# A change to a kernel

A Trainium2 kernel in raw Bass. Each change is traced through the code before it is run; then its result is given, and at the end why.

## The inputs

From the reference program:

~~~python
kernel_name = 'mk_metaformer_d1_conv_nchw256_r4_e2d788'
_drawn_inputs = setup_inputs
def setup_inputs(seed: int=0):
    np.random.seed(seed)
    _w = jnp.asarray
    def _rec_inputs():
        import jax
        import jax.numpy as jnp
        _gk = jax.random.key(seed)
        x = -0.000125 + 0.9999 * jax.random.normal(jax.random.fold_in(_gk, 1), (32, 64, 16, 16), jnp.float32)
        return x
    x = _rec_inputs()
    def _L0_conv_setup():
        import jax, jax.numpy as jnp
        import numpy as np
        _E2M1_GRID = np.array([0.0, 0.5, 1.0, 1.5, 2.0, 3.0, 4.0, 6.0], dtype=np.float32)
        _E2M1_MIDS = np.array([0.25, 0.75, 1.25, 1.75, 2.5, 3.5, 5.0], dtype=np.float32)
        _BLOCK = 16
        def fake_quant_nvfp4(t):
            shape = t.shape
            v = t.reshape(-1, _BLOCK)
            amax = jnp.max(jnp.abs(v), axis=-1, keepdims=True)
            exp = jnp.ceil(jnp.log2(jnp.maximum(amax, jnp.float32(1e-30)) / 6.0))
            scale = jnp.where(amax > 0, jnp.exp2(exp), jnp.float32(1.0))
            u = v / scale
            a = jnp.abs(u)
            grid = jnp.asarray(_E2M1_GRID, dtype=t.dtype)
            mids = jnp.asarray(_E2M1_MIDS, dtype=t.dtype)
            idx = jnp.digitize(a, mids)
            q = jnp.sign(u) * grid[idx]
            return (q * scale).reshape(shape)
        key = jax.random.key(seed)
        kx, kw = jax.random.split(key)
        x = jax.random.normal(kx, (32, 64, 16, 16), dtype=jnp.float32)
        w = jax.random.normal(kw, (64, 64, 3, 3), dtype=jnp.float32) * 0.05
        return {'x': x, 'w': w}
    _L0_conv_all = _L0_conv_setup()
    _L0_conv_in = {k: v for k, v in _L0_conv_all.items() if k in ('w',)}
    del _L0_conv_all
    def _L0_ffn_setup():
        import jax, jax.numpy as jnp
        import numpy as np
        B, T, D, H, E = (16, 1024, 64, 128, 8)
        key = jax.random.key(seed)
        ks = jax.random.split(key, 5)
        x = jax.random.normal(ks[0], (B, T, D), dtype=jnp.float32)
        gate_w = jax.random.normal(ks[1], (D, E), dtype=jnp.float32) * 0.02
        gate_b = jnp.zeros((E,), dtype=jnp.float32)
        W1 = jax.random.normal(ks[2], (E, D, H), dtype=jnp.float32) * 0.02
        b1 = jnp.zeros((E, H), dtype=jnp.float32)
        W2 = jax.random.normal(ks[3], (E, H, D), dtype=jnp.float32) * 0.02
        b2 = jnp.zeros((E, D), dtype=jnp.float32)
        return {'x': x, 'gate_w': gate_w, 'gate_b': gate_b, 'W1': W1, 'b1': b1, 'W2': W2, 'b2': b2}
    _L0_ffn_all = _L0_ffn_setup()
    _L0_ffn_in = {k: v for k, v in _L0_ffn_all.items() if k in ('gate_w', 'gate_b', 'W1', 'b1', 'W2', 'b2')}
    del _L0_ffn_all
    return {'x': x, 'L0_conv_w': _L0_conv_in['w'], 'L0_ffn_gate_w': _L0_ffn_in['gate_w'], 'L0_ffn_gate_b': _L0_ffn_in['gate_b'], 'L0_ffn_W1': _L0_ffn_in['W1'], 'L0_ffn_b1': _L0_ffn_in['b1'], 'L0_ffn_W2': _L0_ffn_in['W2'], 'L0_ffn_b2': _L0_ffn_in['b2']}
def setup_inputs(seed=0):
    import zlib
    import numpy as np
    out = dict(_drawn_inputs(seed))
    spreads = {'L0_ffn_gate_b': (0.0, 0.666), 'L0_ffn_b1': (0.0, 0.8), 'L0_ffn_b2': (0.0, 0.592)}
    factors = {'L0_ffn_gate_w': 5.115, 'L0_ffn_W1': 8.0, 'L0_ffn_W2': 8.0}
    for name, (base, spread) in spreads.items():
        noise = np.random.default_rng([zlib.crc32(name.encode()), seed]).standard_normal(out[name].shape)
        drawn = base * np.exp(spread * noise) if base else spread * noise
        out[name] = jnp.asarray(drawn.astype(out[name].dtype))
    for name, factor in factors.items():
        out[name] = (out[name] * factor).astype(out[name].dtype)
    return out
~~~

## The kernel

This version passes the check below. Parts that the changes do not touch are left out, as marked.

~~~python
import concourse.bass as bass
from concourse import mybir
from contextlib import ExitStack
IMAGES, CH, SIDE = 32, 64, 16
PIX = SIDE * SIDE
EXPERTS, HIDDEN = 8, 128
TAPS = 9
PAIRS = IMAGES // 2
NCH = 8
COLS = PAIRS * PIX
W = COLS // NCH
TILES = W // 128
GROUPS = 2 * TILES
CTOK = GROUPS * 128
BLK = 16
PAD = SIDE + 2
HALF_IN = CH // 2
# ... lines 18 to 25 stand in the diff
SIGN_BIT = -0x80000000
ABS_MASK = 0x7FFFFFFF
MAGIC = 1.5 * 2.0 ** 22
ONE_BITS_2 = 0x7F000000
BELOW_4_3 = 1.33333325386047363281
AMAX_FLOOR = 1e-30
WSCALE = 2.0 ** 13
E2M1_MIDS = (5.0, 3.5, 2.5, 1.75, 1.25, 0.75, 0.25)
def program(nc, x, conv_w, gate_w, gate_b, W1, b1, W2, b2, out):
    fp32, fp16, bf16 = mybir.dt.float32, mybir.dt.float16, mybir.dt.bfloat16
    i32, u32 = mybir.dt.int32, mybir.dt.uint32
    ALU, ACT, AX = mybir.AluOpType, mybir.ActivationFunctionType, mybir.AxisListType
    ds = bass.ds
    x_d = x.rearrange("(q r) c h w -> (r c) q (h w)", r=2)
    out_d = out.rearrange("(q r) c h w -> (r c) q (h w)", r=2)
# ... lines 41 to 46 stand in the diff
        def sb(name, shape, dt=fp32):
            return ctx.enter_context(nc.sbuf_tensor(name, shape, dt))
        def sem(name):
            return ctx.enter_context(nc.semaphore(name))
# ... lines 51 to 57 stand in the diff
        xT = sb("xT", [128, NCH * CTOK], fp16)
        ssum = sb("ssum", [128, NCH, GROUPS])
# ... lines 60 to 70 left out
        sel2 = sb("sel2", [128, GROUPS, EXPERTS])
        sel = sb("sel", [128, GROUPS, EXPERTS])
# ... lines 73 to 82 stand in the diff
        stack_id = sb("stack_id", [128, CH], bf16)
        iota_i = sb("iota_i", [128, GROUPS, EXPERTS], i32)
        iota_e = sb("iota_e", [128, GROUPS, EXPERTS])
        eps1 = sb("eps1", [128, 1])
# ... lines 87 to 93 stand in the diff
        w_amax = sb("w_amax", [128, EXPERTS + 1])
        w_gmax = sb("w_gmax", [128, EXPERTS + 1])
        w_pow = sb("w_pow", [128, EXPERTS + 1])
# ... lines 97 to 105 stand in the diff
        CWN = HALF_IN * TAPS
        cw_u, cw_a, cw_n, cw_m = (scratch[:, 2 * NW + k * CWN:2 * NW + (k + 1) * CWN] for k in range(4))
        cw_steps = scratch[:, 2 * NW + 4 * CWN:2 * NW + 11 * CWN].rearrange("p (k n) -> p k n", k=7)
        BLKS = W // BLK
        amax, bscale = (scratch[:, (6 + k) * NW:(6 + k) * NW + NCH * BLKS].rearrange("p (c b) -> p c b", c=NCH)
# ... lines 111 to 114 left out
        cw_scale = sb("cw_scale", [128, WBLK])
# ... lines 116 to 128 stand in the diff
        border_zero = sem("border_zero")
        w_amax_ready = sem("w_amax_ready")
        w_gmax_ready = sem("w_gmax_ready")
        w_inv_ready = sem("w_inv_ready")
# ... lines 133 to 138 left out
        cw_level_ready = sem("cw_level_ready")
# ... lines 140 to 147 stand in the diff
        ss1 = sem("ss1")
        std1 = sem("std1")
# ... lines 150 to 155 stand in the diff
        exponent_ready = sem("exponent_ready")
        magic_ready = sem("magic_ready")
# ... lines 158 to 164 stand in the diff
        std2 = sem("std2")
        rstd2 = sem("rstd2")
        xn2_ready = sem("xn2_ready")
        xh_ready = sem("xh_ready")
# ... lines 169 to 172 left out
        z_ready = sem("z_ready")
        exp_ready = sem("exp_ready")
# ... lines 175 to 190 stand in the diff
            held = []
            for k, (_, v) in enumerate(waits):
                if not isinstance(v, int):
                    if (eng.engine, k) not in turn:
                        turn[eng.engine, k] = eng.alloc_register(f"count{k}")
                    eng.reg_mov(turn[eng.engine, k], v)
                    v = turn[eng.engine, k]
                held.append(v)
            eng.wait_ge(const_ready, 5)
            for (s, _), v in zip(waits, held):
                eng.wait_ge(s, v)
        def bank(b, n=W):
            return ps[:, ds(b * W, n)]
# ... lines 204 to 206 left out
        def _(sp):
# ... lines 208 to 240 stand in the diff
            def link(ins):
                count[0] += 1
                ins.then_inc(pool_link, 1)
                pool.wait_ge(pool_link, count[0])
# ... lines 245 to 250 left out
            pool.affine_select(out=center[:, :], in_=center[:, :], fill=1.0 - 1.0 / CH, **diag).then_inc(const_ready, 1)
            pool.affine_select(out=identf[:, :], in_=identf[:, :], fill=1.0, **diag).then_inc(const_ready, 1)
# ... lines 253 to 256 left out
            pool.affine_select(out=stack_id[:, :], in_=stack_id[:, :], fill=1.0, compare_op=ALU.not_equal,
                               base=-CH, pattern=[[-1, CH]], channel_multiplier=1).then_inc(const_ready, 1)
            pool.memset(eps1[:, :], LN1_EPS)
            pool.memset(eps2[:, :], LN2_EPS)
            link(pool.iota(iota_i[:, :, :], pattern=[[0, GROUPS], [1, EXPERTS]], base=0, channel_multiplier=0))
# ... lines 262 to 267 stand in the diff
            link(last)
            pool.wait_ge(w_amax_ready, 1)
            pool.partition_all_reduce(w_gmax[:, :], w_amax[:, :], 128, bass.bass_isa.ReduceOp.max).then_inc(w_gmax_ready, 1)
            link(pool.tensor_tensor(cw_steps[:, 0:3, :], cw_steps[:, 0:3, :], cw_steps[:, 3:6, :], ALU.add))
# ... lines 272 to 278 stand in the diff
                               w_inv[:, 0:EXPERTS].unsqueeze(2).to_broadcast([128, EXPERTS, HIDDEN]), ALU.mult)
            pool.tensor_tensor(w_sc[:, NW:NW + EXPERTS], w_raw[:, NW:NW + EXPERTS],
# ... lines 281 to 319 stand in the diff
            def deviation(c, summed, eps, ready):
                act.wait_ge(summed, c + 1)
                act.activation(std[:, ds(c, 1), :], ssum[:, ds(c, 1), :], ACT.Sqrt, bias=eps[:, 0:1],
                               scale=1.0 / CH).then_inc(ready, 1)
# ... lines 324 to 326 left out
            with act.Fori(1, NCH) as c:
# ... lines 328 to 337 stand in the diff
                lanes = slice(r * CH, (r + 1) * CH)
# ... lines 339 to 344 stand in the diff
                               xn[:, ds(c * W, W)].rearrange("p (t r c) -> p t r c", r=2, c=CH), ACT.Copy).then_inc(xh_ready, 1)
            def take_xT(c):
                act.wait_ge(hlT_ready, c + 1)
                act.activation(xT[:, ds(c * CTOK, CTOK)], ps[:, :].bitcast(fp16)[:, ds(c * CTOK, CTOK)], ACT.Copy).then_inc(xT_ready, 1)
            def exponential(c):
                act.wait_ge(z_ready, c + 1)
                act.activation(ex[:, ds(c, 1), :, :], ex[:, ds(c, 1), :, :], ACT.Exp).then_inc(exp_ready, 1)
            for step in range(NCH + 6):
# ... lines 353 to 358 left out
                if 0 <= step - 5 < NCH:
# ... lines 360 to 385 stand in the diff
            base = [0]
            def link(ins, stand=False):
                count[0] += 1
                ins.then_inc(dve_link, 1)
                if stand:
# ... lines 391 to 403 stand in the diff
            link(dve.tensor_reduce(cw_max[:, :], blocks(cw), AX.X, ALU.max, apply_absolute_value=True))
            link(dve.tensor_scalar(cw_max[:, :], cw_max[:, :], AMAX_FLOOR, BELOW_4_3, ALU.max, ALU.mult))
# ... lines 406 to 408 left out
            link(dve.tensor_scalar(cw_inv[:, :], cw_inv[:, :], 4.0, None, ALU.mult))
            link(dve.tensor_tensor(blocks(cw_u), blocks(cw), wide(cw_inv), ALU.mult))
# ... lines 411 to 423 stand in the diff
                dve.wait_ge(squared, c + 1)
                dve.tensor_reduce(ssum[:, ds(c, 1), :].rearrange("p z g -> p (z g)"),
                                  by_group(work[:, ds(c * W, W)]), AX.X, ALU.add).then_inc(summed, 1)
            def invert(c, deviations, inverted):
                dve.wait_ge(deviations, c + 1)
                dve.reciprocal(rstd[:, ds(c, 1), :], std[:, ds(c, 1), :]).then_inc(inverted, 1)
            def normalise(c, inverted, ready):
                dve.wait_ge(inverted, c + 1)
                dve.tensor_tensor(by_group(xn[:, ds(c * W, W)]), by_group(bank(c)), wide_groups(rstd, c),
                                  ALU.mult).then_inc(ready, 1)
            def layernorm(squared, summed, deviations, inverted, ready):
                reduce_squares(0, squared, summed)
# ... lines 436 to 455 stand in the diff
            dve.wait_ge(cwx_zero, 1)
            for half in range(2):
                lanes = slice(half * CH, (half + 1) * CH)
                for r in range(2):
# ... lines 460 to 471 stand in the diff
                dve.tensor_scalar(amax[:, ds(c, 1), :], amax[:, ds(c, 1), :], AMAX_FLOOR, BELOW_4_3 * 2.0 ** 20,
                                  ALU.max, ALU.mult).then_inc(block_bound, 1)
            def block_magics(c):
                dve.wait_ge(block_bound, c + 1)
                dve.tensor_scalar(bscale[:, ds(c, 1), :].bitcast(i32), amax[:, ds(c, 1), :].bitcast(i32), EXP_MASK, MANT_TOP,
                                  ALU.bitwise_and, ALU.bitwise_or).then_inc(block_magic, 1)
            def magics(c):
                dve.wait_ge(block_magic, c + 1)
                dve.wait_ge(exponent_ready, c + 1)
                m = blk(xn[:, ds(c * W, W)])
                dve.scalar_tensor_tensor(m, m, MAGIC, bscale[:, ds(c, 1), :].rearrange("p z b -> p (z b)").unsqueeze(2).to_broadcast([128, BLKS, BLK]),
# ... lines 483 to 489 stand in the diff
            block_magics(0)
# ... lines 491 to 501 left out
            bias(NCH - 2)
# ... lines 503 to 512 stand in the diff
                dve.wait_ge(logits_done, c + 1)
                l = logit[:, ds(c, 1), :, :].rearrange("p z g e -> p (z g) e")
# ... lines 515 to 519 left out
                dve.tensor_tensor(ex[:, ds(c, 1), :, :].rearrange("p z g e -> p (z g) e"), l,
                                  m.unsqueeze(2).to_broadcast([128, GROUPS, EXPERTS]), ALU.subtract).then_inc(z_ready, 1)
            for c in range(3):
                shifted_logits(c)
            def route_copy(c):
                link(dve.tensor_copy(lcur[:, :, :], logit[:, ds(c, 1), :, :].rearrange("p z g e -> p (z g) e")), stand=True)
            def route_max(groups):
                for g in groups:
                    last = dve.max(top[:, g, :], lcur[:, g, :])
                link(last, stand=True)
            def route_index(groups):
                for g in groups:
                    last = dve.max_index(topi[:, g, :], top[:, g, :], lcur[:, g, :])
                link(last)
# ... lines 534 to 536 left out
            def route_sum(c):
                dve.wait_ge(exp_ready, c + 1)
                dve.tensor_reduce(esum[:, :], ex_of(c), AX.X, ALU.add)
            def route_select():
                dve.tensor_tensor(sel1[:, :, :], iota_e[:, :, :], wide_e(topi[:, :, 0:1]), ALU.is_equal)
                link(dve.tensor_tensor(sel2[:, :, :], iota_e[:, :, :], wide_e(topi[:, :, 1:2]), ALU.is_equal))
            def route_gates(c):
                dve.reciprocal(rsum[:, :], esum[:, :])
                link(dve.tensor_tensor(sel[:, :, :], sel1[:, :, :], sel2[:, :, :], ALU.add))
                link(dve.tensor_tensor(picked[:, :, :], ex_of(c), sel[:, :, :], ALU.mult))
                if not (isinstance(c, int) and c == 0):
# ... lines 548 to 584 stand in the diff
            route_index(range(GROUPS))
            shifted_logits(4)
            route_sum(0)
            route_select()
# ... lines 589 to 607 stand in the diff
            def center_chunk(c, src, done):
                for t in range(TILES):
                    col = c * W + t * 128
                    last = pe.matmul(ps[:, col:col + 128], src[:, col:col + 128], center[:, :], start=True, stop=True)
                last.then_inc(done, 1)
# ... lines 613 to 615 left out
            for c in range(NCH):
                if c == NCH - 2:
                    pe.wait_ge(xn1_ready, NCH)
                    pe.wait_ge(cwx_ready, 1)
                    for k in range(TAPS):
                        last = pe.matmul(ps[:, CWT + k * CH:CWT + (k + 1) * CH],
# ... lines 622 to 631 stand in the diff
                    last = pe.transpose(ps[:, col:col + 128], xn[:, col:col + 128], identf[:, :])
                last.then_inc(xnT_ready, 1)
            with pe.Fori(0, NCH) as c:
                pe.wait_ge(q_ready, c + 1)
                for k in range(TAPS):
                    last = pe.matmul(bank(c), cw_bd[:, k, :, :].rearrange("p r o -> p (r o)"),
                                     qpad[:, ds(2 * c, 2), k // 3:k // 3 + SIDE, k % 3:k % 3 + SIDE],
# ... lines 639 to 645 stand in the diff
                for g in range(GROUPS):
                    col = c * CTOK + g * 128
                    last = pe.transpose(ps[:, :].bitcast(fp16)[:, col:col + 128],
                                        hl[:, c, g, :, :].rearrange("p z c -> p (z c)"), identh[:, :])
                last.then_inc(hlT_ready, 1)
            def logits(c):
# ... lines 652 to 657 left out
                last.then_inc(logits_done, 1)
# ... lines 659 to 662 left out
                    logits(c - 2)
# ... lines 664 to 721 stand in the diff
    import numpy as np
# ... lines 723 to 735 left out
~~~

## The check

Each version is built for the chip and then run in the instruction-level simulator with its race detector on. The run must end, and the outputs must be finite and agree with the reference within bounds. A version can fail by a data race, a semaphore race, a deadlock, NaN or inf, wrong values, a read of memory that it has not written, or a refusal by the build. The simulator fills memory that was never written with NaN and refuses most reads of bytes that still belong to an earlier tile.

## Change 1, to the kernel above

~~~diff
--- before.py
+++ after.py
@@ -18,8 +18,7 @@
 WBLK = HALF_IN * TAPS // BLK
 LN1_EPS, LN2_EPS = 1e-6, 1e-5
 UNITS = EXPERTS
-P_RING = 4
-H_PAIR = [0, 1, 2, 0, 1, 2, 0, 1]
+H_RING = 4
 G2_LAG = 2
 EXP_MASK = 0x7F800000
 MANT_TOP = 0x00400000
@@ -41,6 +40,7 @@
     cw_d = conv_w.rearrange("o (f i) a b -> f o (i a b)", f=2)
     W1_d = W1.rearrange("e d h -> d e h")
     W2_d = W2.rearrange("e h d -> h e d")
+    rows = nc.dram_tensor("gate_rows", [NCH, EXPERTS * GROUPS, 128], mybir.dt.float32, kind="Internal").ap()
     row_of = lambda v: v.rearrange("(a n) -> a n", a=1)
     ctx = ExitStack()
     with ctx:
@@ -51,7 +51,7 @@
         x_sb = sb("x_sb", [128, COLS])
         x2 = sb("x2", [128, COLS])
         work = sb("work", [128, COLS])
-        p_sb = work[:, :].rearrange("p (k n) -> p k n", k=P_RING)
+        h_sb = work[:, :].rearrange("p (k n) -> p k n", k=H_RING)
         xn = sb("xn", [128, COLS])
         qpad = sb("qpad", [128, PAIRS, PAD, PAD], bf16)
         hl = sb("hl", [128, NCH, GROUPS, 2, CH], fp16)
@@ -73,10 +73,8 @@
         picked = sb("picked", [128, GROUPS, EXPERTS])
         gate = sb("gate", [128, EXPERTS, GROUPS])
         gateT = sb("gateT", [EXPERTS * GROUPS, 128])
-        gate8 = sb("gate8", [128, CTOK])
-        grow = sb("grow", [1, EXPERTS * CTOK])
-        gbc = sb("gbc", [128, EXPERTS, CTOK])
-        o_sb = sb("o_sb", [128, 2, W])
+        gbc = sb("gbc", [128, 2, EXPERTS, W])
+        y_sb = sb("y_sb", [128, H_RING, W])
         center = sb("center", [128, 128])
         identf = sb("identf", [128, 128])
         identh = sb("identh", [128, 128], fp16)
@@ -87,7 +85,7 @@
         eps2 = sb("eps2", [128, 1])
         NW = EXPERTS * HIDDEN
         w_raw = sb("w_raw", [128, NW + EXPERTS])
-        scratch = gbc[:, :, :].rearrange("p e n -> p (e n)")
+        scratch = gbc[:, :, :, :].rearrange("p s e n -> p (s e n)")
         w_sc = scratch[:, 0:NW + EXPERTS]
         w_hi = sb("w_hi", [128, NW + EXPERTS], fp16)
         w_lo = sb("w_lo", [128, NW + EXPERTS], fp16)
@@ -97,9 +95,9 @@
         w_inv = sb("w_inv", [128, EXPERTS + 1])
         w_back = sb("w_back", [128, EXPERTS + 1])
         w2_sb = sb("w2_sb", [128, EXPERTS, CH])
-        b1_raw = sb("b1_raw", [EXPERTS, HIDDEN])
-        b1_sb = sb("b1_sb", [128, EXPERTS])
-        b2_sb = sb("b2_sb", [128, CH])
+        bias_raw = sb("bias_raw", [EXPERTS, HIDDEN + 2 * CH])
+        bias_sb = sb("bias_sb", [128, 2 * EXPERTS])
+        b1_sb, b2_sb = bias_sb[:, 0:EXPERTS], bias_sb[:, EXPERTS:2 * EXPERTS]
         gb_row = sb("gb_row", [1, EXPERTS])
         gb_sb = sb("gb_sb", [128, EXPERTS])
         cw = sb("cw", [128, HALF_IN * TAPS])
@@ -116,13 +114,12 @@
         cw_x = sb("cw_x", [128, TAPS, 2, 2, HALF_IN], bf16)
         cw_bd = sb("cw_bd", [128, TAPS, 2, CH], bf16)
         ps = ctx.enter_context(nc.psum_tensor("ps", [128, 8 * W], fp32))
-        ACC, SPARE = 6, 7
+        Y, SPARE = 4, 6
         CWT = (NCH - 2) * W
-        B1T = NCH * W - 128
+        BT = NCH * W - 128
         x_in = [sem(f"x_in{c}") for c in range(NCH)]
         w_in = sem("w_in")
         cw_in = sem("cw_in")
-        w2_in = sem("w2_in")
         b_in = sem("b_in")
         const_ready = sem("const_ready")
         pool_link = sem("pool_link")
@@ -140,8 +137,8 @@
         cwx_ready = sem("cwx_ready")
         cwT_ready = sem("cwT_ready")
         cwbd_ready = sem("cwbd_ready")
-        b1T_ready = sem("b1T_ready")
-        b1_ready = sem("b1_ready")
+        bT_ready = sem("bT_ready")
+        bias_ready = sem("bias_ready")
         dve_link = sem("dve_link")
         cent1 = sem("cent1")
         sq1 = sem("sq1")
@@ -150,6 +147,7 @@
         rstd1 = sem("rstd1")
         xn1_ready = sem("xn1_ready")
         xnT_ready = sem("xnT_ready")
+        v_ready = sem("v_ready")
         block_max = sem("block_max")
         block_bound = sem("block_bound")
         block_magic = sem("block_magic")
@@ -158,7 +156,9 @@
         biased_ready = sem("biased_ready")
         q_ready = sem("q_ready")
         conv_done = sem("conv_done")
+        conv_taken = sem("conv_taken")
         x2_ready = sem("x2_ready")
+        x2_last = sem("x2_last")
         cent2 = sem("cent2")
         sq2 = sem("sq2")
         ss2 = sem("ss2")
@@ -175,16 +175,14 @@
         gate_ready = sem("gate_ready")
         gateT_done = sem("gateT_done")
         gateT_ready = sem("gateT_ready")
-        gate8_zero = sem("gate8_zero")
-        grow_in = sem("grow_in")
-        gate8_in = sem("gate8_in")
-        gbc_ready = sem("gbc_ready")
+        rows_out = sem("rows_out")
+        gbc_in = [[sem(f"gbc_in{s}{h}") for h in range(2)] for s in range(2)]
         g1_done = sem("g1_done")
         gelu_done = sem("gelu_done")
-        p_ready = sem("p_ready")
         g2_done = sem("g2_done")
-        o_ready = sem("o_ready")
-        o_stored = [sem("o_stored0"), sem("o_stored1")]
+        weighted = sem("weighted")
+        added = sem("added")
+        out_stored = sem("out_stored")
         block = ctx.enter_context(nc.Block())
         turn = {}
         def wait_alone(eng, *waits):
@@ -208,33 +206,42 @@
             for c in range(NCH):
                 sp.dma_start(x_sb[:, c * W:(c + 1) * W].rearrange("p (q n) -> p q n", n=PIX),
                              x_d[:, 2 * c:2 * c + 2, :]).then_inc(x_in[c], 16)
-            def gate_rows(c):
-                wait_alone(sp, (gateT_ready, c + 1))
-                if not (isinstance(c, int) and c == 0):
-                    wait_alone(sp, (gbc_ready, UNITS * c))
-                sp.dma_start(grow[0:1, :], gateT[:, :]).then_inc(grow_in, 16)
-                if not (isinstance(c, int) and c == 0):
-                    wait_alone(sp, (g2_done, UNITS * (c - 1) + 1))
-                sp.dma_start(gate8[0:EXPERTS, :], gateT[:, :]).then_inc(gate8_in, 16)
-            def store(c, slot):
-                wait_alone(sp, (o_ready, c + 1))
-                sp.dma_start(out_d[:, ds(2 * c, 2), :],
-                             o_sb[:, slot, :].rearrange("p (q n) -> p q n", n=PIX)).then_inc(o_stored[slot], 16)
-            sp.dma_start(b1_raw[:, :], b1).then_inc(b_in, 16)
+            for half in range(2):
+                sp.dma_start(w_raw[half * CH:(half + 1) * CH, 0:NW].rearrange("p (e h) -> p e h", e=EXPERTS),
+                             W1_d).then_inc(w_in, 16)
+                sp.dma_start(w_raw[half * CH:(half + 1) * CH, NW:NW + EXPERTS], gate_w).then_inc(w_in, 16)
+            sp.dma_start(bias_raw[:, 0:HIDDEN], b1).then_inc(b_in, 16)
+            for r in range(2):
+                sp.dma_start(bias_raw[:, HIDDEN + r * CH:HIDDEN + (r + 1) * CH], b2).then_inc(b_in, 16)
             sp.dma_start(gb_row[0:1, :], row_of(gate_b)).then_inc(b_in, 16)
             sp.dma_start(w2_sb[:, :, :], W2_d).then_inc(b_in, 16)
-            sp.wait_ge(gate8_zero, 2)
-            sp.dma_start(b2_sb[0:EXPERTS, :], b2).then_inc(b_in, 16)
-            gate_rows(0)
-            gate_rows(1)
+            def spread_gates(c, slot):
+                wait_alone(sp, (gateT_ready, c + 1))
+                sp.dma_start(rows[ds(c, 1), :, :].rearrange("z k n -> (z k) n"), gateT[:, :]).then_inc(rows_out, 16)
+                if isinstance(c, int) and c < 2:
+                    wait_alone(sp, (rows_out, 16 * (c + 1)))
+                else:
+                    wait_alone(sp, (rows_out, 16 * (c + 1)), (weighted, UNITS * (c - 1)))
+                for h in range(2):
+                    experts = slice(h * EXPERTS // 2, (h + 1) * EXPERTS // 2)
+                    for r in range(2):
+                        row = rows[ds(c, 1), :, :].rearrange("z (e r t) n -> (z r) e (t n)", e=EXPERTS, r=2)
+                        sp.dma_start(gbc[r * CH:(r + 1) * CH, slot, experts, :],
+                                     row[r, experts, :].partition_broadcast(CH)).then_inc(gbc_in[slot][h], 16)
+            def store(c):
+                wait_alone(sp, (added, UNITS * (c + 1)))
+                sp.dma_start(out_d[:, ds(2 * c, 2), :],
+                             x2[:, ds(c * W, W)].rearrange("p (q n) -> p q n", n=PIX)).then_inc(out_stored, 16)
+            spread_gates(0, 0)
+            spread_gates(1, 1)
             with sp.Fori(0, (NCH - 2) // 2) as i:
                 for s in range(2):
-                    store(2 * i + s, s)
-                    gate_rows(2 * i + s + 2)
-            store(NCH - 2, 0)
-            store(NCH - 1, 1)
-            for s in range(2):
-                sp.wait_ge(o_stored[s], 16 * (NCH // 2))
+                    spread_gates(2 * i + s + 2, s)
+                    store(2 * i + s)
+            store(NCH - 2)
+            store(NCH - 1)
+            sp.wait_ge(out_stored, 16 * NCH)
+            sp.wait_ge(rows_out, 16 * NCH)
         @block.gpsimd
         def _(pool):
             count = [0]
@@ -262,6 +269,7 @@
             pool.tensor_copy(iota_e[:, :, :], iota_i[:, :, :]).then_inc(const_ready, 1)
             pool.memset(cw_bd[:, :, :, :].rearrange("p a b c -> p (a b c)").bitcast(fp32), 0.0)
             pool.memset(cw_x[:, :, :, :, :].rearrange("p a b c d -> p (a b c d)").bitcast(fp32), 0.0).then_inc(cwx_zero, 1)
+            pool.memset(qpad[:, :, :, :].rearrange("p a b c -> p (a b c)").bitcast(fp32), 0.0).then_inc(border_zero, 1)
             pool.wait_ge(cw_abs_ready, 1)
             for k, (mid, step) in enumerate(zip(E2M1_MIDS, (4.0, 2.0, 2.0, 1.0, 1.0, 1.0, 1.0))):
                 last = pool.tensor_scalar(cw_steps[:, k, :], cw_a[:, :], mid, step, ALU.is_ge, ALU.mult)
@@ -272,7 +280,6 @@
             link(pool.tensor_tensor(cw_steps[:, 0, :], cw_steps[:, 0, :], cw_steps[:, 1, :], ALU.add))
             link(pool.tensor_tensor(cw_steps[:, 2, :], cw_steps[:, 2, :], cw_steps[:, 6, :], ALU.add))
             pool.tensor_tensor(cw_m[:, :], cw_steps[:, 0, :], cw_steps[:, 2, :], ALU.add).then_inc(cw_level_ready, 1)
-            pool.memset(qpad[:, :, :, :].rearrange("p a b c -> p (a b c)").bitcast(fp32), 0.0).then_inc(border_zero, 1)
             pool.wait_ge(w_inv_ready, 1)
             pool.tensor_tensor(w_sc[:, 0:NW].rearrange("p (e h) -> p e h", e=EXPERTS),
                                w_raw[:, 0:NW].rearrange("p (e h) -> p e h", e=EXPERTS),
@@ -281,39 +288,47 @@
                                w_inv[:, EXPERTS:EXPERTS + 1].to_broadcast([128, EXPERTS]), ALU.mult).then_inc(w_sc_ready, 1)
             pool.wait_ge(w_hi_ready, 1)
             pool.tensor_tensor(w_lo[:, :], w_sc[:, :], w_hi[:, :], ALU.subtract).then_inc(w_lo_ready, 1)
-            pool.wait_ge(b_in, 64)
+            pool.wait_ge(b_in, 80)
             pool.partition_broadcast(gb_sb[:, :], gb_row[0:1, :], 128).then_inc(gb_ready, 1)
             pool.wait_ge(border_zero, 1)
-            with pool.Fori(0, NCH) as c:
-                pool.wait_ge(biased_ready, c + 1)
+            def quantised(c):
+                wait_alone(pool, (biased_ready, c + 1))
                 pool.tensor_tensor(qpad[:, ds(2 * c, 2), 1:SIDE + 1, 1:SIDE + 1],
                                    work[:, ds(c * W, W)].rearrange("p (q h w) -> p q h w", q=2, h=SIDE),
                                    xn[:, ds(c * W, W)].rearrange("p (q h w) -> p q h w", q=2, h=SIDE),
                                    ALU.subtract).then_inc(q_ready, 1)
+            def residual(c):
+                wait_alone(pool, (conv_taken, c + 1))
+                pool.tensor_tensor(x2[:, ds(c * W, W)], x2[:, ds(c * W, W)], x_sb[:, ds(c * W, W)], ALU.add).then_inc(x2_ready, 1)
+            quantised(0)
+            quantised(1)
+            with pool.Fori(2, NCH) as c:
+                quantised(c)
+                residual(c - 2)
+            residual(NCH - 2)
             with pool.Fori(0, NCH) as c:
-                pool.wait_ge(xh_ready, c + 1)
+                wait_alone(pool, (xh_ready, c + 1))
                 pool.tensor_tensor(hl[:, ds(c, 1), :, 1, :].rearrange("p z (r t) c -> p (z t) r c", r=2),
                                    xn[:, ds(c * W, W)].rearrange("p (t r c) -> p t r c", r=2, c=CH),
                                    hl[:, ds(c, 1), :, 0, :].rearrange("p z (r t) c -> p (z t) r c", r=2),
                                    ALU.subtract).then_inc(xl_ready, 1)
-            def broadcast_gates(c):
-                pool.wait_ge(grow_in, 16 * (c + 1))
-                for e in range(EXPERTS):
-                    if not (isinstance(c, int) and c == 0):
-                        wait_alone(pool, (p_ready, UNITS * (c - 1) + e + 1))
-                    pool.partition_broadcast(gbc[:, e, :], grow[0:1, e * CTOK:(e + 1) * CTOK], 128).then_inc(gbc_ready, 1)
-            broadcast_gates(0)
+            def add_unit(c, u):
+                n = UNITS * c + u
+                if isinstance(n, int) and n == 0:
+                    wait_alone(pool, (weighted, n + 1))
+                else:
+                    wait_alone(pool, (weighted, n + 1), (added, n))
+                pool.tensor_tensor(x2[:, ds(c * W, W)], x2[:, ds(c * W, W)], y_sb[:, u % H_RING, :],
+                                   ALU.add).then_inc(added, 1)
+            for u in range(UNITS):
+                add_unit(0, u)
             with pool.Fori(1, NCH) as c:
-                broadcast_gates(c)
+                for u in range(UNITS):
+                    add_unit(c, u)
         @block.scalar
         def _(act):
             for half in range(2):
                 act.dma_start(cw[half * CH:(half + 1) * CH, :], cw_d[half, :, :]).then_inc(cw_in, 16)
-            for half in range(2):
-                act.dma_start(w_raw[half * CH:(half + 1) * CH, 0:NW].rearrange("p (e h) -> p e h", e=EXPERTS),
-                              W1_d).then_inc(w_in, 16)
-            for half in range(2):
-                act.dma_start(w_raw[half * CH:(half + 1) * CH, NW:NW + EXPERTS], gate_w).then_inc(w_in, 16)
             def square(c, centered, squared):
                 act.wait_ge(centered, c + 1)
                 act.activation(work[:, ds(c * W, W)], bank(c), ACT.Square).then_inc(squared, 1)
@@ -328,10 +343,15 @@
                 square(c, cent1, sq1)
                 deviation(c - 1, ss1, eps1, std1)
             deviation(NCH - 1, ss1, eps1, std1)
+            def take_v(c):
+                act.wait_ge(xnT_ready, c + 1)
+                act.activation(work[:, ds(c * W, W)], bank(c), ACT.Copy).then_inc(v_ready, 1)
+            for c in range(NCH - 2):
+                take_v(c)
             act.wait_ge(w_sc_ready, 1)
             act.activation(w_hi[:, :], w_sc[:, :], ACT.Copy).then_inc(w_hi_ready, 1)
-            act.wait_ge(b1T_ready, 1)
-            act.activation(b1_sb[:, :], ps[:, B1T:B1T + EXPERTS], ACT.Copy).then_inc(b1_ready, 1)
+            act.wait_ge(bT_ready, 1)
+            act.activation(bias_sb[:, :], ps[:, BT:BT + 2 * EXPERTS], ACT.Copy).then_inc(bias_ready, 1)
             act.wait_ge(cwT_ready, 1)
             act.wait_ge(cwx_zero, 1)
             for r in range(2):
@@ -339,6 +359,11 @@
                 last = act.activation(cw_bd[lanes, :, r, :],
                                       ps[lanes, CWT:CWT + TAPS * CH].rearrange("p (k o) -> p k o", k=TAPS), ACT.Copy)
                 last.then_inc(cwbd_ready, 1)
+            for c in range(NCH - 2, NCH):
+                take_v(c)
+            with act.Fori(0, NCH - 1) as c:
+                act.wait_ge(conv_done, c + 1)
+                act.activation(x2[:, ds(c * W, W)], bank(c), ACT.Copy).then_inc(conv_taken, 1)
             def high_half(c):
                 act.wait_ge(xn2_ready, c + 1)
                 act.activation(hl[:, ds(c, 1), :, 0, :].rearrange("p z (r t) c -> p (z t) r c", r=2),
@@ -360,26 +385,30 @@
                     take_xT(step - 5)
                 if step >= NCH + 2:
                     exponential(step - NCH - 2)
+            def take_gateT(c, bank_at):
+                act.wait_ge(gateT_done, c + 1)
+                if not (isinstance(c, int) and c == 0):
+                    act.wait_ge(rows_out, 16 * c)
+                act.activation(gateT[:, :], ps[0:EXPERTS * GROUPS, bank_at * W:bank_at * W + 128],
+                               ACT.Copy).then_inc(gateT_ready, 1)
+            take_gateT(0, 0)
             for c in range(4, NCH):
                 exponential(c)
-            def take_gateT(c):
-                act.wait_ge(gateT_done, c + 1)
-                if not (isinstance(c, int) and c == 0):
-                    act.wait_ge(grow_in, 16 * c)
-                    act.wait_ge(gate8_in, 16 * c)
-                act.activation(gateT[:, :], ps[0:EXPERTS * GROUPS, SPARE * W:SPARE * W + 128], ACT.Copy).then_inc(gateT_ready, 1)
-            def gelus(c, last=False):
+            def gelus(c, gates=True):
                 for u in range(UNITS):
-                    act.wait_ge(g1_done, UNITS * c + u + 1)
-                    h = bank(2 * H_PAIR[u], 2 * W)
-                    act.activation(h, h, ACT.Gelu, bias=b1_sb[:, u:u + 1], scale=w_back[:, u:u + 1]).then_inc(gelu_done, 1)
-                    if u == 6 and not last:
-                        take_gateT(c + 1)
-            take_gateT(0)
+                    n = UNITS * c + u
+                    act.wait_ge(g1_done, n + 1)
+                    if not (isinstance(n, int) and n < H_RING):
+                        act.wait_ge(g2_done, n - H_RING + 1)
+                    act.activation(h_sb[:, u % H_RING, :], bank(2 * (u % 2), 2 * W), ACT.Gelu,
+                                   bias=b1_sb[:, u:u + 1], scale=w_back[:, u:u + 1]).then_inc(gelu_done, 1)
+                    if u == 2 and gates:
+                        take_gateT(c + 1, SPARE)
             act.activation(std[:, 0, 0:1], eps1[:, 0:1], ACT.Gelu)
-            with act.Fori(0, NCH - 1) as c:
+            gelus(0)
+            with act.Fori(1, NCH - 1) as c:
                 gelus(c)
-            gelus(NCH - 1, last=True)
+            gelus(NCH - 1, gates=False)
         @block.vector
         def _(dve):
             count = [0]
@@ -391,13 +420,6 @@
                     wait_alone(dve, (dve_link, base[0] + count[0]))
                 else:
                     dve.wait_ge(dve_link, base[0] + count[0])
-            def loop(first, last, per, body):
-                start = count[0]
-                with dve.Fori(first, last) as c:
-                    base[0], count[0] = (c - first) * per + start, 0
-                    body(c)
-                    assert count[0] == per, count[0]
-                base[0], count[0] = 0, start + per * (last - first)
             dve.wait_ge(cw_in, 32)
             blocks = lambda t: t[:, :].rearrange("p (b k) -> p b k", k=BLK)
             wide = lambda t: t[:, :].unsqueeze(2).to_broadcast([128, WBLK, BLK])
@@ -411,13 +433,6 @@
             dve.tensor_scalar(cw_a[:, :].bitcast(i32), cw_u[:, :].bitcast(i32), ABS_MASK, None,
                               ALU.bitwise_and).then_inc(cw_abs_ready, 1)
             dve.tensor_scalar(cw_u[:, :].bitcast(i32), cw_u[:, :].bitcast(i32), SIGN_BIT, None, ALU.bitwise_and)
-            dve.wait_ge(w_in, 64)
-            dve.tensor_reduce(w_amax[:, 0:EXPERTS], w_raw[:, 0:NW].rearrange("p (e h) -> p e h", e=EXPERTS), AX.X,
-                              ALU.max, apply_absolute_value=True)
-            dve.tensor_reduce(w_amax[:, EXPERTS:EXPERTS + 1], w_raw[:, NW:NW + EXPERTS], AX.X,
-                              ALU.max, apply_absolute_value=True).then_inc(w_amax_ready, 1)
-            dve.memset(gate8[:, :], 0.0).then_inc(gate8_zero, 1)
-            dve.memset(b2_sb[:, :], 0.0).then_inc(gate8_zero, 1)
             def wide_groups(t, c):
                 return t[:, ds(c, 1), :].rearrange("p z g -> p (z g)").unsqueeze(2).to_broadcast([128, GROUPS, CH])
             def reduce_squares(c, squared, summed):
@@ -436,20 +451,18 @@
                 reduce_squares(1, squared, summed)
                 invert(0, deviations, inverted)
                 with dve.Fori(2, NCH) as c:
-                    normalise(c - 2, inverted, ready)
                     reduce_squares(c, squared, summed)
                     invert(c - 1, deviations, inverted)
+                    normalise(c - 2, inverted, ready)
+                invert(NCH - 1, deviations, inverted)
                 normalise(NCH - 2, inverted, ready)
-                invert(NCH - 1, deviations, inverted)
                 normalise(NCH - 1, inverted, ready)
             layernorm(sq1, ss1, std1, rstd1, xn1_ready)
-            dve.wait_ge(w_gmax_ready, 1)
-            link(dve.tensor_scalar(w_gmax[:, :], w_gmax[:, :], AMAX_FLOOR, None, ALU.max))
-            link(dve.tensor_scalar(w_pow[:, :].bitcast(i32), w_gmax[:, :].bitcast(i32), EXP_MASK, None, ALU.bitwise_and))
-            link(dve.tensor_scalar(w_inv[:, :].bitcast(i32), w_pow[:, :].bitcast(i32), -1.0, float(ONE_BITS_2), ALU.mult, ALU.add))
-            dve.tensor_scalar(w_back[:, :], w_pow[:, :], 1.0 / WSCALE, None, ALU.mult)
-            link(dve.tensor_scalar(w_inv[:, :], w_inv[:, :], WSCALE, None, ALU.mult))
-            dve.engine_nop().then_inc(w_inv_ready, 1)
+            dve.wait_ge(w_in, 64)
+            dve.tensor_reduce(w_amax[:, 0:EXPERTS], w_raw[:, 0:NW].rearrange("p (e h) -> p e h", e=EXPERTS), AX.X,
+                              ALU.max, apply_absolute_value=True)
+            dve.tensor_reduce(w_amax[:, EXPERTS:EXPERTS + 1], w_raw[:, NW:NW + EXPERTS], AX.X,
+                              ALU.max, apply_absolute_value=True).then_inc(w_amax_ready, 1)
             dve.wait_ge(cw_level_ready, 1)
             link(dve.tensor_tensor(blocks(cw_a), blocks(cw_m), wide(cw_scale), ALU.mult))
             link(dve.tensor_tensor(cw_n[:, :].bitcast(i32), cw_a[:, :].bitcast(i32), cw_u[:, :].bitcast(i32), ALU.bitwise_or))
@@ -460,12 +473,20 @@
                     last = dve.tensor_copy(cw_x[lanes, :, r, half, :],
                                            cw_n[lanes, :].rearrange("p (i k) -> p k i", k=TAPS))
             last.then_inc(cwx_ready, 1)
+            dve.wait_ge(w_gmax_ready, 1)
+            link(dve.tensor_scalar(w_gmax[:, :], w_gmax[:, :], AMAX_FLOOR, None, ALU.max))
+            link(dve.tensor_scalar(w_pow[:, :].bitcast(i32), w_gmax[:, :].bitcast(i32), EXP_MASK, None, ALU.bitwise_and))
+            link(dve.tensor_scalar(w_inv[:, :].bitcast(i32), w_pow[:, :].bitcast(i32), -1.0, float(ONE_BITS_2), ALU.mult, ALU.add))
+            dve.tensor_scalar(w_back[:, :], w_pow[:, :], 1.0 / WSCALE, None, ALU.mult)
+            link(dve.tensor_scalar(w_inv[:, :], w_inv[:, :], WSCALE, None, ALU.mult))
+            dve.engine_nop().then_inc(w_inv_ready, 1)
             blk = lambda a: a.rearrange("p (b k) -> p b k", k=BLK)
             def block_maxima(c):
                 dve.wait_ge(xnT_ready, c + 1)
                 dve.tensor_reduce(amax[:, ds(c, 1), :].rearrange("p z b -> p (z b)"), blk(bank(c)), AX.X, ALU.max, apply_absolute_value=True).then_inc(block_max, 1)
             def exponents(c):
-                dve.tensor_scalar(xn[:, ds(c * W, W)].bitcast(i32), bank(c).bitcast(i32), EXP_MASK, None,
+                dve.wait_ge(v_ready, c + 1)
+                dve.tensor_scalar(xn[:, ds(c * W, W)].bitcast(i32), work[:, ds(c * W, W)].bitcast(i32), EXP_MASK, None,
                                   ALU.bitwise_and).then_inc(exponent_ready, 1)
             def block_bounds(c):
                 dve.wait_ge(block_max, c + 1)
@@ -483,7 +504,7 @@
                                          ALU.mult, ALU.max).then_inc(magic_ready, 1)
             def bias(c):
                 dve.wait_ge(magic_ready, c + 1)
-                dve.tensor_tensor(work[:, ds(c * W, W)], bank(c), xn[:, ds(c * W, W)], ALU.add).then_inc(biased_ready, 1)
+                dve.tensor_tensor(work[:, ds(c * W, W)], work[:, ds(c * W, W)], xn[:, ds(c * W, W)], ALU.add).then_inc(biased_ready, 1)
             block_maxima(0)
             exponents(0)
             block_bounds(0)
@@ -503,10 +524,8 @@
             block_magics(NCH - 1)
             magics(NCH - 1)
             bias(NCH - 1)
-            def residual(c):
-                dve.wait_ge(conv_done, c + 1)
-                dve.tensor_tensor(x2[:, ds(c * W, W)], bank(c), x_sb[:, ds(c * W, W)], ALU.add).then_inc(x2_ready, 1)
-            loop(0, NCH, 0, residual)
+            dve.wait_ge(conv_done, NCH)
+            dve.tensor_tensor(x2[:, (NCH - 1) * W:], bank(NCH - 1), x_sb[:, (NCH - 1) * W:], ALU.add).then_inc(x2_last, 1)
             layernorm(sq2, ss2, std2, rstd2, xn2_ready)
             dve.wait_ge(gb_ready, 1)
             def shifted_logits(c):
@@ -548,37 +567,29 @@
                     dve.wait_ge(gateT_done, c)
                 dve.tensor_tensor(gate[:, :, :].rearrange("p e g -> p g e"), picked[:, :, :],
                                   wide_e(rsum[:, :].unsqueeze(2)), ALU.mult).then_inc(gate_ready, 1)
-            def weigh(c, u):
+            def weigh(c, u, slot, times):
                 n = UNITS * c + u
-                dve.wait_ge(gelu_done, n + 1)
-                dve.wait_ge(gbc_ready, n + 1)
-                if not (isinstance(n, int) and n < P_RING):
-                    dve.wait_ge(g2_done, n - P_RING + 1)
-                dve.tensor_tensor(p_sb[:, u % P_RING, :], bank(2 * H_PAIR[u], 2 * W), gbc[:, u, :],
-                                  ALU.mult).then_inc(p_ready, 1)
-            def finish(c, slot, stored):
-                dve.wait_ge(g2_done, UNITS * (c + 1))
-                if stored is not None:
-                    dve.wait_ge(o_stored[slot], stored)
-                dve.tensor_tensor(o_sb[:, slot, :], bank(ACC), x2[:, ds(c * W, W)], ALU.add).then_inc(o_ready, 1)
-            def ffn(c, slot_before, stored, route=True, first=False):
+                dve.wait_ge(g2_done, n + 1)
+                if u % (EXPERTS // 2) == 0:
+                    dve.wait_ge(gbc_in[slot][u // (EXPERTS // 2)], 32 * times)
+                if not (isinstance(n, int) and n < H_RING):
+                    dve.wait_ge(added, n - H_RING + 1)
+                dve.scalar_tensor_tensor(y_sb[:, u % H_RING, :], bank(Y + u % 2), b2_sb[:, u:u + 1],
+                                         gbc[:, slot, u, :], ALU.add, ALU.mult).then_inc(weighted, 1)
+            def ffn(c, slot, times, route=True):
                 for u in range(UNITS):
-                    weigh(c, u)
-                    if u == G2_LAG - 1 and not first:
-                        finish(c - 1, slot_before, stored)
+                    weigh(c, u, slot, times)
                     if route and u == 0:
-                        route_copy(c + 1)
-                        route_sum(c + 1)
+                        route_copy(c + 2)
+                        route_sum(c + 2)
                     if route and u == 1:
-                        route_max(range(GROUPS // 2))
+                        route_max(range(GROUPS))
                     if route and u == 2:
-                        route_max(range(GROUPS // 2, GROUPS))
+                        route_index(range(GROUPS))
                     if route and u == 3:
-                        route_index(range(GROUPS))
+                        route_select()
                     if route and u == 4:
-                        route_select()
-                    if route and u == 5:
-                        route_gates(c + 1)
+                        route_gates(c + 2)
             route_copy(0)
             route_max(range(GROUPS))
             shifted_logits(3)
@@ -589,19 +600,24 @@
             route_gates(0)
             for c in range(5, NCH):
                 shifted_logits(c)
-            PER = 7
-            ffn(0, None, None, first=True)
-            ffn(1, 0, None)
-            ffn(2, 1, None)
+            route_copy(1)
+            route_max(range(GROUPS))
+            route_index(range(GROUPS))
+            route_sum(1)
+            route_select()
+            route_gates(1)
+            PER = 6
+            ffn(0, 0, 1)
+            ffn(1, 1, 1)
             start = count[0]
             with dve.Fori(1, (NCH - 2) // 2) as i:
                 base[0], count[0] = (i - 1) * (2 * PER) + start, 0
                 for s in range(2):
-                    ffn(2 * i + 1 + s, s, 16 * i)
+                    ffn(2 * i + s, s, i + 1)
                 assert count[0] == 2 * PER, count[0]
             base[0], count[0] = 0, start + 2 * PER * ((NCH - 2) // 2 - 1)
-            ffn(NCH - 1, 0, 16 * (NCH // 2 - 1), route=False)
-            finish(NCH - 1, 1, 16 * (NCH // 2 - 1))
+            for s in range(2):
+                ffn(NCH - 2 + s, s, NCH // 2, route=False)
         @block.tensor
         def _(pe):
             pe.wait_ge(const_ready, 5)
@@ -622,10 +638,13 @@
                                          cw_x[:, k, :, :, :].rearrange("p a b c -> p (a b c)"), stack_id[:, :],
                                          start=True, stop=True)
                     last.then_inc(cwT_ready, 1)
-                    pe.wait_ge(b_in, 64)
-                    pe.transpose(ps[:, B1T:B1T + EXPERTS], b1_raw[:, :], identf[0:EXPERTS, 0:EXPERTS]).then_inc(b1T_ready, 1)
+                    pe.wait_ge(b_in, 80)
+                    for k in range(2):
+                        last = pe.transpose(ps[:, BT + k * EXPERTS:BT + (k + 1) * EXPERTS],
+                                            bias_raw[:, k * HIDDEN:(k + 1) * HIDDEN], identf[0:EXPERTS, 0:EXPERTS])
+                    last.then_inc(bT_ready, 1)
                     pe.wait_ge(cwbd_ready, 2)
-                    pe.wait_ge(b1_ready, 1)
+                    pe.wait_ge(bias_ready, 1)
                 pe.wait_ge(xn1_ready, c + 1)
                 for t in range(TILES):
                     col = c * W + t * 128
@@ -639,7 +658,10 @@
                                      start=(k == 0), stop=(k == TAPS - 1))
                 last.then_inc(conv_done, 1)
             for c in range(NCH):
-                pe.wait_ge(x2_ready, c + 1)
+                if c < NCH - 1:
+                    pe.wait_ge(x2_ready, c + 1)
+                else:
+                    pe.wait_ge(x2_last, 1)
                 center_chunk(c, x2, cent2)
             def transpose_halves(c):
                 pe.wait_ge(xl_ready, c + 1)
@@ -664,58 +686,51 @@
             logits(NCH - 2)
             logits(NCH - 1)
             def transpose_gates(c):
-                if isinstance(c, int) and c == 0:
-                    pe.wait_ge(gate_ready, 1)
-                    pe.wait_ge(z_ready, NCH)
+                if isinstance(c, int) and c <= 1:
+                    pe.wait_ge(gate_ready, c + 1)
+                    pe.wait_ge(z_ready, SPARE + 1 if c else 1)
                 else:
                     wait_alone(pe, (gate_ready, c + 1), (gateT_ready, c))
-                pe.transpose(ps[0:EXPERTS * GROUPS, SPARE * W:SPARE * W + 128],
+                at = 0 if isinstance(c, int) and c == 0 else SPARE * W
+                pe.transpose(ps[0:EXPERTS * GROUPS, at:at + 128],
                              gate[:, :, :].rearrange("p e g -> p (e g)"), identf[:, :]).then_inc(gateT_done, 1)
             def first_product(c, u):
-                if isinstance(c, int) and c == 0:
-                    if u < 3:
-                        pe.wait_ge(z_ready, 2 * (u + 1))
-                    else:
-                        pe.wait_ge(p_ready, u - 2)
-                elif u < 2:
-                    pe.wait_ge(p_ready, UNITS * c - 1 + u)
-                elif u > 2:
-                    pe.wait_ge(p_ready, UNITS * c + u - 2)
+                n = UNITS * c + u
+                if isinstance(n, int) and n < 2:
+                    pe.wait_ge(z_ready, 2 * (u + 1))
+                    pe.wait_ge(gateT_ready, 1)
+                else:
+                    pe.wait_ge(gelu_done, n - 1)
                 for w_half in (w_hi, w_lo):
                     for r in range(2):
-                        last = pe.matmul(bank(2 * H_PAIR[u] + r), w_half[:, u * HIDDEN:(u + 1) * HIDDEN],
+                        last = pe.matmul(bank(2 * (u % 2) + r), w_half[:, u * HIDDEN:(u + 1) * HIDDEN],
                                          xT[:, ds(c * CTOK + r * W, W)], start=(w_half is w_hi), stop=(w_half is w_lo))
                 last.then_inc(g1_done, 1)
             def second_product(c, u):
-                if u == 0:
-                    pe.wait_ge(gate8_in, 16 * (c + 1))
-                    if not (isinstance(c, int) and c == 0):
-                        pe.wait_ge(o_ready, c)
-                    if isinstance(c, int) and c == 0:
-                        pe.wait_ge(z_ready, ACC + 1)
-                    for r in range(2):
-                        pe.matmul(ps[r * CH:(r + 1) * CH, ACC * W:(ACC + 1) * W], b2_sb[:, :], gate8[:, r * W:(r + 1) * W],
-                                  start=True, stop=False)
-                pe.wait_ge(p_ready, UNITS * c + u + 1)
+                n = UNITS * c + u
+                pe.wait_ge(gelu_done, n + 1)
+                if isinstance(n, int) and n < 2:
+                    pe.wait_ge(z_ready, Y + u + 1)
+                else:
+                    pe.wait_ge(weighted, n - 1)
                 for r in range(2):
-                    last = pe.matmul(ps[r * CH:(r + 1) * CH, ACC * W:(ACC + 1) * W], w2_sb[:, u, :],
-                                     p_sb[:, u % P_RING, r * W:(r + 1) * W], start=False, stop=(u == UNITS - 1))
+                    last = pe.matmul(ps[r * CH:(r + 1) * CH, (Y + u % 2) * W:(Y + u % 2 + 1) * W], w2_sb[:, u, :],
+                                     h_sb[:, u % H_RING, r * W:(r + 1) * W], start=True, stop=True)
                 last.then_inc(g2_done, 1)
-            def ffn(c, route=True, first=False):
+            def ffn(c, gates=True, first=False):
                 for u in range(UNITS):
                     first_product(c, u)
-                    if first and u == 0:
-                        transpose_gates(0)
                     if u >= G2_LAG:
                         second_product(c, u - G2_LAG)
                     elif not first:
                         second_product(c - 1, u - G2_LAG + UNITS)
-                    if u == 6 and route:
+                    if u == 1 and gates:
                         transpose_gates(c + 1)
+            transpose_gates(0)
             ffn(0, first=True)
             with pe.Fori(1, NCH - 1) as c:
                 ffn(c)
-            ffn(NCH - 1, route=False)
+            ffn(NCH - 1, gates=False)
             for u in range(UNITS - G2_LAG, UNITS):
                 second_product(NCH - 1, u)
 def kernel(x, L0_conv_w, L0_ffn_gate_w, L0_ffn_gate_b, L0_ffn_W1, L0_ffn_b1, L0_ffn_W2, L0_ffn_b2):
~~~

### Trace

1. Hunks in order.
- Constants: `H_RING` replaces `P_RING`/`H_PAIR`; DRAM `gate_rows` is added.
- Buffers: `h_sb` lies over `work`; `gbc` becomes [128,2,8,512]; `y_sb`, `bias_raw` and `bias_sb` come in; `gate8`, `grow`, `o_sb` go out.
- PSUM: `Y`=4, `SPARE`=6, `BT`=3968. Semaphores: `v_ready`, `conv_taken`, `x2_last`, `rows_out`, `gbc_in`, `weighted`, `added`, `out_stored`.
- SP: weight loads, `spread_gates`, `store` from `x2`.
- Pool: earlier qpad memset, `residual`, `add_unit`.
- ACT: `take_v`, conv copies, `take_gateT`, gelu into `h_sb`.
- DVE: reordered layernorm and weight scales, `exponents` from `work`, `weigh`, routing two chunks ahead.
- PE: bias transposes, new bank waits, second product into banks 4/5.

2. Shapes. W=512, TILES=4, GROUPS=8, CTOK=1024. Old and new `gbc` both hold 8192 floats per partition. `h_sb` is 4x1024=4096 columns, exactly `work`. Added `y_sb` takes 8 KiB, while `grow` (32 KiB), `gate8` and `o_sb` leave. The space shrinks.

3. Scratch over `gbc`. `cw_steps` ends at 2048+3168=5216, below the `amax` base 6144. The first `gbc` DMA follows `gateT_ready` 1, which follows routing, logits, conv and the weight split. It comes after the scratch consumers.

4. Biases. `b_in` gets b1, two b2, gate_b and W2: five DMAs, 80, matching both waits. `bias_raw[:, 128:256]` is b2 twice, so its transpose gives partition r*64+c the value b2[e,c]. `BT` is 3968..3983; the conv weights end at 3072+576=3648. ACT waits for `bT_ready` before reading either, so PE no longer writes bank 7 then.

5. Preparation order: can it deadlock? DVE ends layernorm 1 and raises `w_amax_ready`; Pool then makes `w_gmax` and `cw_level_ready`; DVE raises `cwx_ready`, then `w_inv_ready`; Pool makes `w_sc`. ACT takes v for 0..5, which PE transposes before its stop at c=6, then w_hi, bias, cw_bd. PE then transposes 6 and 7, and ACT takes them. No edge points back.

6. Layernorm reorder. For c=2: reduce(2), invert(1), normalise(0). The ACT loop squares c and then makes deviation c-1, so reduce(2) needs square(2), and invert(1) needs deviation(1) in that same trip. The tail does invert(7), normalise(6), normalise(7), all supplied. In layernorm 2 the lag of `high_half` in the step loop is left out; a lag of two placed after deviation, or of three, both close. This stays a small unknown.

7. v copy. `act.activation(work..., bank(c), ACT.Copy)` waits `xnT_ready` c+1. Work's squares were reduced before xn1 was produced, so the write is ordered. `exponents` waits `v_ready` c+1. `bias` rewrites work in place after `magic_ready`. But `block_maxima(c)` also waits only `xnT_ready` c+1 and reads bank(c): does nothing order it against `take_v(c)`? Indeed nothing does. Both are reads, so no value can differ by order. The Trainium skill's PSUM page, however, counts two engines reading one bank and quadrant at once as a collision. In time, ACT takes 0..5 as PE delivers them, while DVE still has the layernorm tail, weight reductions and conv weights to do. For 6 and 7, ACT copies as soon as they arrive, while DVE starts its block work at chunk 0. Overlap is therefore unlikely in a run, though not excluded. This remains the open risk.

8. Conv. PE waits `q_ready` c+1, which follows v_ready and bias, so both readers of bank c are finished. ACT copies 0..6 to x2; Pool adds x_sb after `conv_taken` c+1; DVE does chunk 7 after `conv_done` 8. Pool runs quantised(0), (1), then quantised(c), residual(c-2), then residual(6): trip c=7 waits `conv_taken` 6, supplied by conv 5. PE centres 0..6 on `x2_ready` and 7 on `x2_last`. Pool gives seven increments, enough. ACT's later square write to work follows q_ready through cent2.

9. Gate transposes. Chunk 0 uses bank 0 after `z_ready` 1; first_product 0 and 1 wait `gateT_ready` 1. Chunk 1 uses bank 6 after `z_ready` 7. Chunk 2 waits `gateT_ready` 2, chunk 1's evacuation. ACT's `take_gateT(c)` waits `rows_out` 16*c, the DMA that read the preceding gateT. Only one such DMA can be in flight, so those counts are unambiguous. DVE's gate rewrite waits `gateT_done` c.

10. Spread. Row e*8+r*4+t of gateT is split as `(e r t)`, giving 512 contiguous tokens per (e,r), matching hl's `(r t)` grouping. The DRAM read follows `rows_out` 16*(c+1). Each slot and half gets 32 per chunk; DVE uses times 1 for 0/1, 2 for 2/3, 3 for 4/5, 4 for 6/7. Refilling chunk 2 waits `weighted` 8, all of chunk 0; chunk 7 waits 48, through chunk 5. The next fill cannot feed an old wait.

11. Rings. First product n waits `gelu_done` n-1, so unit n-2 has left its bank pair. Gelu n waits `g2_done` n-3, so unit n-4 has left the h slot. Second product n waits `gelu_done` n+1 and `weighted` n-1, freeing bank 4 or 5. Its two partition halves are separate quadrants, both `start=True`. `weigh` waits `added` n-3 for y slot n%4. Values n=0, 1, 4, 20 and 63 satisfy these. `scalar_tensor_tensor` has one PSUM input, one SBUF tensor and a [128,1] scalar, legal on DVE, and gives (y+b2)*gate, the same term that was formerly accumulated.

12. Accumulation. Pool waits `weighted` n+1 and `added` n, ordering the in-place x2 chain. Store c waits `added` 8(c+1); `out_stored` is waited only at 128.

13. Deadlock in the steady part. SP's spread of c+2 needs gates from DVE ffn(c) u=4, PE ffn(c+1) u=1 and ACT gelus(c+1) u=2. ACT there needs rows of c+1, issued earlier, before SP's store(c-1). PE there needs only `weighted` within chunk c. All advance. Before ffn, route_gates(1) needs `gateT_done` 1, free after gates(0); exponentials 4..7 follow take_gateT(0) and precede their need.

14. Link count. Copy, max, index, select and two in gates give 6 = PER; two chunks per trip give 12, and base is (i-1)*12+start. Routing covers 2..7, and the last two chunks have none.

15. Weighing. No certain fault appears. The riskiest new access is ACT's read of bank(c) beside `block_maxima(c)`; against the later conv write it is closed by `dve.wait_ge(v_ready, c + 1)`, but between the two readers only their timing separates them. Next come the gbc refills, closed by `(weighted, UNITS * (c - 1))`. The forecast is a pass, with a PSUM bank conflict as the main alternative.

Verdict before the run: it passes the check (chance of passing: 77 in 100).

### Result

The version failed with a data race.

~~~text
PsumBankConflict: PSUM bank conflict (core 0): DVE READ(ps) and the earlier Activation READ(ps) both use PSUM bank 0, partitions 0-31, and nothing orders them: the earlier instruction is Activation instruction #20 and engine DVE is only synchronized with Activation instructions through #19.
Prior Instruction I-510 : ACT Activation wait:S[xnT_ready]>=1 out=[dt.float32@work_set:[[4096, 128], [1, 512]]] in=[dt.float32@ps_set:[[4096, 128], [1, 512]], 0, 1, 0] func=ActivationFunctionType.Copy  update:S[v_ready]++1
Current Instruction I-854 : DVE TensorReduce wait:S[xnT_ready]>=1 out=[dt.float32@gbc_set+6144:[[8192, 128], [1, 32]]] in=[dt.float32@ps_set:[[4096, 128], [16, 32], [1, 16]]] op=AluOpType.max axis=AxisListType.X apply_absolute_value=True  update:S[block_max]++1
~~~

## Trying a fix

Step 7 found this fault: I-510 is `take_v(0)`, I-854 is `block_maxima(0)`, and both read `ps` bank 0 with only `xnT_ready` >= 1 behind them. The repair must order DVE's read after ACT's copy, whose completion `v_ready` already counts.

~~~diff
--- before.py
+++ after.py
@@ -483,5 +483,5 @@
             blk = lambda a: a.rearrange("p (b k) -> p b k", k=BLK)
             def block_maxima(c):
-                dve.wait_ge(xnT_ready, c + 1)
+                dve.wait_ge(v_ready, c + 1)
                 dve.tensor_reduce(amax[:, ds(c, 1), :].rearrange("p z b -> p (z b)"), blk(bank(c)), AX.X, ALU.max, apply_absolute_value=True).then_inc(block_max, 1)
             def exponents(c):
~~~

`v_ready` c+1 follows ACT's read of bank c, which follows PE's transpose, so one wait orders both for all eight chunks. No new cycle: the block work follows `w_inv_ready` and `cwx_ready`, which ACT and PE need before chunks 6 and 7, and `exponents` waits for the same count. The counts and space are unchanged. What remains is a hidden fault later, chiefly the partly left-out step loop against the reordered second layernorm. Chance of passing: 85 in 100.

The patched version passed the check.

The run confirms the added order: `block_maxima` now starts after ACT's copy of the same chunk, and no second fault showed; the patched version was not run on a chip. The patch cures the fault and keeps the change whole. It gives up any overlap of the two reads of one chunk. The "must" of the try is too strong: the bank rule asks only that the two reads be ordered, in either direction. The wait on `v_ready` in `exponents` is now redundant for chunk 0, because `block_maxima(0)` stands before `exponents(0)` on DVE; the lines that order the other chunks are left out. The partly left-out step loop, named as a risk, raised no fault.

## Why change 1 failed

The deciding rule is in the Trainium skill's PSUM page: two engines on one bank and quadrant at the same time collide, reads against reads included, and colliding readers mostly get wrong data. Before the change, `block_maxima`, `exponents` and `bias` all read the bank on DVE, one in-order queue, and ACT had no read there at that stage. The reads would collide on a chip if they overlap; whether they do in this schedule was not tested.

The trace in hindsight. Step 7 found the exact pair and asked the right question: "does nothing order it against `take_v(c)`? Indeed nothing does." It then went wrong by weighing time: "Overlap is therefore unlikely in a run". That estimate stood in for an ordering edge, although the check runs with its race detector on.

Step 15 repeated the error: it used `dve.wait_ge(v_ready, c + 1)` to close only the later conv write, conceded that timing alone parts the readers, and still forecast a pass. The same wait, put in front of the reduction in place of the one on `xnT_ready`, is what the patched version relies on.

Step 6 left the second layernorm's order as "a small unknown"; the patched version's pass settles it for this check.

To carry over. When a change gives a second engine an access, even a read, to a PSUM bank and quadrant that another engine reads or writes, look for semaphore waits that order the two accesses, directly or through other engines, in either direction; a shared wait on the producer does not order two readers, and an estimated gap in time does not replace it.
